# A change to a kernel

A Trainium2 kernel in Tile for eight cores. Each change is traced through the code before it is run; then its result is given, and at the end why.

## The inputs

From the reference program:

~~~python
kernel_name = 'mk_adj_resnorm_d1_adj_r2_eda5fe'
~~~

The reference program's inputs, by name, type and shape, before any split over the cores:

~~~text
x: bfloat16 [64, 128, 512]
adj: bfloat16 [64, 128, 128]
L0_gnn_n2e_q_w: bfloat16 [512, 512]
L0_gnn_n2e_q_b: bfloat16 [512]
L0_gnn_n2e_k_w: bfloat16 [512, 512]
L0_gnn_n2e_k_b: bfloat16 [512]
L0_gnn_n2e_v_w: bfloat16 [512, 512]
L0_gnn_n2e_v_b: bfloat16 [512]
L0_gnn_e2n_q_w: bfloat16 [512, 512]
L0_gnn_e2n_q_b: bfloat16 [512]
L0_gnn_e2n_k_w: bfloat16 [512, 512]
L0_gnn_e2n_k_b: bfloat16 [512]
L0_gnn_e2n_v_w: bfloat16 [512, 512]
L0_gnn_e2n_v_b: bfloat16 [512]
L0_gnn_norm1_g: bfloat16 [512]
L0_gnn_norm1_b: bfloat16 [512]
L0_gnn_norm2_g: bfloat16 [512]
L0_gnn_norm2_b: bfloat16 [512]
L0_gnn_norm3_g: bfloat16 [512]
L0_gnn_norm3_b: bfloat16 [512]
L0_gnn_ffn_w1: bfloat16 [2048, 512]
L0_gnn_ffn_b1: bfloat16 [2048]
L0_gnn_ffn_w2: bfloat16 [512, 2048]
L0_gnn_ffn_b2: bfloat16 [512]
~~~

## The kernel

This version passes the check below.

~~~python
from concourse import mybir
import concourse.bass as bass
import concourse.replica_groups as rg
from concourse.libnrt import PhysicalAddress
from concourse.masks import make_identity
BF = mybir.dt.bfloat16
F32 = mybir.dt.float32
ACT = mybir.ActivationFunctionType
OP = mybir.AluOpType
AX = mybir.AxisListType
ADD_MIN = None
NG = 8
P = 128
D = 512
H = 8
EPS = 1e-5
NEG = -1e30
T0 = 4
def input_shard_spec():
    ax = ("core_a", "core_b", "hbm")
    pre = "L0_gnn_"
    spec = {"x": (ax, None, None), "adj": (ax, None, None)}
    for nme in ("e2n_q_w", "e2n_k_w", "e2n_v_w"):
        spec[pre + nme] = (ax[:2], ax[2])
    spec[pre + "ffn_w1"] = (ax, None)
    spec[pre + "ffn_w2"] = (None, ax)
    spec[pre + "ffn_b1"] = (ax,)
    return spec
def kernel(tc, ins, outs):
    nc = tc.nc
    out = outs[0][:]
    W = {k[len("L0_gnn_"):]: v[:] for k, v in ins.items() if k.startswith("L0_gnn_")}
    x, adj = ins["x"][:], ins["adj"][:]
    import contextlib
    es = contextlib.ExitStack()
    with es:
        const = es.enter_context(tc.sbuf_pool(name="const", bufs=1))
        wp = es.enter_context(tc.sbuf_pool(name="wp", bufs=1))
        stg = es.enter_context(tc.sbuf_pool(name="stg", bufs=1))
        act = es.enter_context(tc.sbuf_pool(name="act", bufs=2))
        att = es.enter_context(tc.sbuf_pool(name="att", bufs=2))
        sml = es.enter_context(tc.sbuf_pool(name="sml", bufs=4))
        ps_s = es.enter_context(tc.psum_pool(name="ps_s", bufs=4))
        ps_t = es.enter_context(tc.psum_pool(name="ps_t", bufs=2))
        ps_m = es.enter_context(tc.psum_pool(name="ps_m", bufs=2))
        dram = es.enter_context(tc.tile_pool(name="dram", bufs=1, space=bass.MemoryType.DRAM))
        idb = const.tile([P, P], BF, name="idb")
        make_identity(nc, idb[:])
        warm = const.tile([P, 1], F32, name="warm")
        nc.vector.memset(warm[:], 0.0)
        wz = const.tile([P, D], BF, name="wz")
        nc.vector.memset(wz[:], 0.0)
        epst = const.tile([P, 1], F32, name="epst")
        nc.vector.memset(epst[:], EPS)
        mhalf = const.tile([P, 1], F32, name="mhalf")
        nc.gpsimd.memset(mhalf[:], -0.5)
        xn = const.tile([P, NG, D], BF, name="xn")
        xr = x.rearrange("g p f -> p g f")
        stage = act.tile([P, 16, D], BF, name="stage", tag="hT", bufs=1)
        def wsrc(name):
            return W[name].rearrange("(c p) i -> p c i", p=P)
        rowsA = ["n2e_q_b", "n2e_k_b"]
        rowsB = ["e2n_q_b", "e2n_k_b", "norm1_g", "norm1_b", "norm2_g", "norm2_b"]
        NA, NR = 8, 4 * 6 + 2 + 8
        NB = NR - NA
        vrowA = const.tile([NA, P], BF, name="vrowA")
        vrowB = att.tile([P, 4, P], BF, name="vrowB", tag="bb", bufs=1)[0:NB, 0, :]
        col = {}
        def load_rows(names, t, r0, base, eng):
            for nme in names:
                n = W[nme].shape[0] // P
                eng.dma_start(out=t[r0 - base:r0 - base + n, :], in_=W[nme].rearrange("(c p) -> c p", p=P))
                col[nme] = r0
                r0 += n
        bcn = ["n2e_v_b", "e2n_v_b", "norm2_g", "norm2_b", "ffn_b2", "norm3_g", "norm3_b"]
        bc = {nme: const.tile([P, D], BF, name="bc_" + nme) for nme in bcn}
        def load_bc(nme, eng):
            eng.dma_start(out=bc[nme][:], in_=W[nme].unsqueeze(0).to_broadcast([P, D]))
        xT = [const.tile([P, 4, D], BF, name=f"xT{h}") for h in range(2)]
        wT = {}
        for nme in ["n2e_q_w", "n2e_k_w", "n2e_v_w"]:
            wT[nme] = wp.tile([P, 4, D], BF, name="T_" + nme)
        WE, WF = 768, 2052
        mineE = wp.tile([P, WE], BF, name="mineE")
        mineF = wp.tile([P, WF], BF, name="mineF")
        allE = wp.tile([P, 8, WE], BF, name="allE")
        allF = wp.tile([P, 8, WF], BF, name="allF")
        raw = stage[:, 0:2, :].rearrange("p a (b f) -> p (a b) f", f=256)
        def load_T(dst, src):
            nc.sync.dma_start_transpose(out=dst, in_=src)
        xrows = x.rearrange("g p f -> (g p) f")
        load_rows(rowsA, vrowA, 0, 0, nc.scalar)
        load_rows(rowsB, vrowB, NA, NA, nc.gpsimd)
        adn = const.tile([P, NG, P], BF, name="adn")
        sE = stg.tile([P, 3, 256], BF, name="sE")
        load_T(xT[0][:, :, 0:256], xrows[0:256, :])
        load_T(wT["n2e_q_w"][:], W["n2e_q_w"])
        load_T(wT["n2e_k_w"][:], W["n2e_k_w"])
        ar = adj.rearrange("g p f -> p g f")
        nc.scalar.dma_start(out=adn[:, 0:2, :], in_=ar[:, 0:2, :])
        load_rows(["ffn_b1"], vrowB, NR - 2, NA, nc.scalar)
        load_bc("n2e_v_b", nc.sync)
        load_T(wT["n2e_v_w"][:], W["n2e_v_w"])
        load_T(xT[0][:, :, 256:512], xrows[256:512, :])
        nc.sync.dma_start(out=adn[:, 2:8, :], in_=ar[:, 2:8, :])
        load_T(raw, W["ffn_w1"])
        load_T(xT[1][:], xrows[512:1024, :])
        load_T(mineF[:, 1024:2048].rearrange("p (c o) -> p c o", c=2), W["ffn_w2"])
        for k, nme in enumerate(("e2n_k_w", "e2n_v_w", "e2n_q_w")):
            nc.sync.dma_start(out=sE[:, k, :], in_=W[nme])
        nc.sync.dma_start(out=xn[:, 0:4, :], in_=xr[:, 0:4, :])
        load_bc("e2n_v_b", nc.sync)
        PE, DVE, SCA, POOL, SP = (mybir.EngineType.PE, mybir.EngineType.DVE, mybir.EngineType.Activation, mybir.EngineType.Pool,
                                  mybir.EngineType.SP)
        evi = [0]
        def evac(dst, src):
            evi[0] += 1
            if evi[0] % 3 == 0:
                nc.scalar.activation(dst, src, ACT.Copy)
            else:
                nc.vector.tensor_copy(dst, src)
        vcol = const.tile([P, NR], F32, name="vcol")
        vcolb = const.tile([P, NR], BF, name="vcolb")
        def do_vcol(vrow, r0, n):
            pt = ps_t.tile([P, 8, P], BF, name="tp", tag="tp")
            nc.tensor.transpose(pt[:, 0, 0:n], vrow, idb[0:n, 0:n])
            nc.vector.tensor_copy(vcol[:, r0:r0 + n], pt[:, 0, 0:n])
            nc.vector.tensor_copy(vcolb[:, r0:r0 + n], pt[:, 0, 0:n])
        def vc(nme, c):
            k = col[nme] + c
            return vcol[:, k:k + 1]
        def w1_lhs(ic, f):
            return allF[:, f // 2, ic * 256 + (f % 2) * P:ic * 256 + (f % 2) * P + P]
        def w2_rhs(f):
            return allF[:, f // 2, 1024 + (f % 2) * D:1024 + (f % 2) * D + D]
        def k2_lhs(ic, oc):
            return allE[:, 2 * oc + ic // 2, (ic % 2) * 384:(ic % 2) * 384 + P]
        def v2_rhs(ic):
            return allE[:, ic // 2::2, (ic % 2) * 384 + P:(ic % 2) * 384 + 256]
        def q2_lhs(ic, oc):
            return allE[:, 2 * oc + ic // 2, (ic % 2) * 384 + 256:(ic % 2) * 384 + 384]
        def n2e_lhs(nme):
            return lambda ic, oc: wT[nme][:, ic, oc * P:(oc + 1) * P]
        mB = const.tile([P, NG, P], BF, name="mB")
        mBT = const.tile([P, NG, P], BF, name="mBT")
        r3 = const.tile([P, NG, D], BF, name="r3")
        b1r = const.tile([P, 8, 4], BF, name="b1r")
        b1c = const.tile([P, 16], F32, name="b1c")
        k2b = const.tile([P, 4], F32, name="k2b")
        v2b = const.tile([P, D], F32, name="v2b")
        cb2 = const.tile([P, D], BF, name="cb2")
        qT = [act.tile([P, 4, D], BF, name="qT", tag="qT") for h in range(2)]
        kT = [act.tile([P, 4, D], BF, name="kT", tag="kT") for h in range(2)]
        q2T = [act.tile([P, 4, D], BF, name="q2T", tag="q2T") for h in range(2)]
        k2T = [act.tile([P, 4, D], BF, name="k2T", tag="k2T") for h in range(2)]
        n1T = [act.tile([P, 4, D], BF, name="n1T", tag="n1T") for h in range(2)]
        n2T = [act.tile([P, 4, D], BF, name="n2T", tag="n2T") for h in range(2)]
        def do_masks(lo, hi):
            nc.vector.tensor_scalar(out=mB[:, lo:hi, :], in0=adn[:, lo:hi, :], scalar1=0.0, scalar2=NEG, op0=OP.is_le, op1=OP.mult)
            pt = ps_t.tile([P, NG, P], BF, name="tp", tag="tp")
            for g in range(lo, hi):
                nc.tensor.transpose(pt[:, g, :], mB[:, g, :], idb[:])
            nc.vector.tensor_copy(mBT[:, lo:hi, :], pt[:, lo:hi, :])
        def proj_units(dst, wt, src, bias, pr):
            ts = slice(pr * 256, pr * 256 + 256)
            def one(o2):
                pm = ps_m.tile([P, 2, 256], F32, name="mm", tag="mm")
                for k in range(2):
                    for ic in range(4):
                        nc.tensor.matmul(pm[:, k, :], lhsT=wt(ic, o2 * 2 + k), rhs=src[:, ic, ts],
                                         start=(ic == 0), stop=(ic == 3))
                for k in range(2):
                    nc.scalar.activation(dst[:, o2 * 2 + k, ts], pm[:, k, :], ACT.Identity, bias=bias(o2 * 2 + k))
            return [lambda o2=o2: one(o2) for o2 in range(2)]
        def e2n_bias():
            b0 = col["norm1_b"]
            bb = att.tile([P, 4, P], BF, name="bb", tag="bb", bufs=1)
            nc.gpsimd.tensor_copy(out=bb[:], in_=vcolb[:, b0:b0 + 4].unsqueeze(2).to_broadcast([P, 4, P]))
            def keys():
                pm = ps_m.tile([P, D], F32, name="mm", tag="mm")
                for oc in range(4):
                    for ic in range(4):
                        nc.tensor.matmul(pm[:, oc:oc + 1], lhsT=k2_lhs(ic, oc), rhs=vcolb[:, b0 + ic:b0 + ic + 1],
                                         start=(ic == 0), stop=(ic == 3))
                kb = col["e2n_k_b"]
                nc.vector.tensor_tensor(out=k2b[:], in0=pm[:, 0:4], in1=vcol[:, kb:kb + 4], op=OP.add)
            def values():
                pm = ps_m.tile([P, D], F32, name="mm", tag="mm")
                for ic in range(4):
                    nc.tensor.matmul(pm[:], lhsT=bb[:, ic, :], rhs=v2_rhs(ic), start=(ic == 0), stop=(ic == 3))
                nc.vector.tensor_tensor(out=v2b[:], in0=pm[:], in1=bc["e2n_v_b"][:], op=OP.add)
            return [keys, values]
        def e2n_gain(ic):
            kv = allE[:, ic // 2::2, (ic % 2) * 384:(ic % 2) * 384 + 256]
            nc.vector.tensor_scalar(out=kv, in0=kv, scalar1=vc("norm1_g", ic), scalar2=None, op0=OP.mult)
        def prep_E():
            pt = ps_t.tile([P, 8, P], BF, name="tp", tag="tp")
            for j in range(2):
                for k in range(3):
                    nc.tensor.transpose(pt[:, 3 * j + k, :], sE[:, k, j * P:(j + 1) * P], idb[:])
            nc.vector.tensor_copy(mineE[:], pt[:, 0:6, :].rearrange("p a b -> p (a b)"))
        def prep_F():
            b0, kb = col["norm2_b"], col["ffn_b1"]
            pm = ps_m.tile([P, D], F32, name="mm", tag="mm")
            for c in range(2):
                for ic in range(4):
                    nc.tensor.matmul(pm[:, c:c + 1], lhsT=raw[:, ic, c * P:(c + 1) * P],
                                     rhs=vcolb[:, b0 + ic:b0 + ic + 1], start=(ic == 0), stop=(ic == 3))
            b1 = sml.tile([P, 2], F32, name="b1", tag="b1")
            nc.vector.tensor_tensor(out=b1[:], in0=pm[:, 0:2], in1=vcol[:, kb:kb + 2], op=OP.add)
            nc.vector.tensor_copy(mineF[:, 2048:2050], b1[:])
            nc.vector.tensor_tensor(out=mineF[:, 2050:2052], in0=b1[:], in1=mineF[:, 2048:2050], op=OP.subtract)
            for ic in range(4):
                nc.vector.tensor_scalar(out=mineF[:, ic * 256:(ic + 1) * 256], in0=raw[:, ic, :],
                                        scalar1=vc("norm2_g", ic), scalar2=None, op0=OP.mult)
        class Att:
            def __init__(self, kind, g):
                self.kind, self.g = kind, g
                self.normed = False
                self.hf, self.gi = divmod(g, 4)
                self.ts = slice(self.gi * P, (self.gi + 1) * P)
                if kind == 1:
                    self.q, self.k, self.mask, self.wv, self.src = qT[self.hf], kT[self.hf], mBT, (lambda ic: wT["n2e_v_w"][:, ic, :]), xT[self.hf]
                else:
                    self.q, self.k, self.mask, self.wv, self.src = q2T[self.hf], k2T[self.hf], mB, v2_rhs, n1T[self.hf]
            def scores(self):
                self.sc = [ps_s.tile([P, 4, P], F32, name="sc", tag="sc") for _ in range(2)]
                self.nmx = sml.tile([P, H], F32, name="nmx", tag="nmx")
                self.sm = sml.tile([P, H], F32, name="sm", tag="sm")
                for a in range(2):
                    r = slice(64 * a, 64 * a + 64)
                    for c in range(4):
                        nc.tensor.matmul(self.sc[a][:, c, :], lhsT=self.q[r, c, self.ts], rhs=self.k[r, c, self.ts],
                                         start=True, stop=True)
            def maskmax(self, half):
                for c in (2 * half, 2 * half + 1):
                    for a in range(2):
                        h = 2 * c + a
                        nc.vector.tensor_tensor_reduce(out=self.sc[a][:, c, :], in0=self.sc[a][:, c, :],
                                                       in1=self.mask[:, self.g, :], scale=-0.125, scalar=3e38,
                                                       op0=OP.add, op1=OP.min, accum_out=self.nmx[:, h:h + 1])
            def vproj(self, pool, tag, plain=False):
                self.v = att.tile([P, D], BF, name="v", tag="v", bufs=3)
                pm = pool.tile([P, D], F32, name="pv", tag=tag)
                for ic in range(4):
                    nc.tensor.matmul(pm[:], lhsT=self.src[:, ic, self.ts], rhs=self.wv(ic),
                                     start=(ic == 0), stop=(ic == 3))
                self.xvt = xn[:, self.g, :]
                if plain:
                    nc.scalar.activation(self.v[:], pm[:], ACT.Copy)
                    self.xvt = r3[:, self.g, :]
                    nc.gpsimd.tensor_tensor(out=self.xvt, in0=xn[:, self.g, :], in1=bc["n2e_v_b"][:], op=OP.add)
                    return
                vb = bc["n2e_v_b"] if self.kind == 1 else v2b
                nc.vector.tensor_tensor(out=self.v[:], in0=pm[:], in1=vb[:], op=OP.add)
            def exp(self, a):
                if a == 0:
                    self.w = att.tile([P, 2, 4, P], BF, name="w", tag="w")
                for c in range(4):
                    h = 2 * c + a
                    nc.scalar.activation(self.w[:, a, c, :], self.sc[a][:, c, :], ACT.Exp, bias=self.nmx[:, h:h + 1],
                                         scale=-1.0, accum_out=self.sm[:, h:h + 1])
            def wtrans_dma(self):
                self.wt = att.tile([P, 2, 4, P], BF, name="wt", tag="wt")
                nc.sync.dma_start_transpose(out=self.wt[:].rearrange("p a c f -> p (a c) f"),
                                            in_=self.w[:].rearrange("p a c f -> p (a c f)"))
            def wtrans(self):
                self.pt = ps_t.tile([P, 2, 4, P], BF, name="tp", tag="tp")
                for a in range(2):
                    for c in range(4):
                        nc.tensor.transpose(self.pt[:, a, c, :], self.w[:, a, c, :], idb[:])
                self.wt = att.tile([P, 2, 4, P], BF, name="wt", tag="wt")
                nc.vector.tensor_copy(self.wt[:], self.pt[:])
            def recip(self):
                self.rs = sml.tile([P, H], F32, name="rs", tag="rs")
                nc.vector.reciprocal(self.rs[:], self.sm[:])
            def av(self, pool, tag):
                self.pav = pool.tile([P, H, 64], F32, name="av", tag=tag)
                for h in range(H):
                    nc.tensor.matmul(self.pav[:, h, :], lhsT=self.wt[:, h % 2, h // 2, :],
                                     rhs=self.v[:, h * 64:(h + 1) * 64], start=True, stop=True)
            def zmul(self):
                self.z = att.tile([P, D], F32, name="z", tag="z")
                nc.vector.tensor_tensor(out=self.z[:].rearrange("p (h d) -> p h d", h=H), in0=self.pav[:],
                                        in1=self.rs[:].unsqueeze(2).to_broadcast([P, H, 64]), op=OP.mult)
            def resid(self):
                nc.gpsimd.tensor_tensor(out=self.z[:], in0=self.z[:], in1=self.xvt, op=OP.add)
            def bn_stats(self):
                if self.normed:
                    return
                self.st = sml.tile([P, 6], F32, name="st", tag="st")
                nc.vector.bn_stats(self.st[:], self.z[:])
            def bn_aggr(self):
                if self.normed:
                    return
                self.normed = True
                self.mv = sml.tile([P, 2], F32, name="mv", tag="mv")
                self.rstd = sml.tile([P, 1], F32, name="rstd", tag="rstd")
                nc.vector.bn_aggr(self.mv[:], self.st[:])
                nc.gpsimd.tensor_scalar(out=self.rstd[:], in0=self.mv[:, 1:2], scalar1=EPS, scalar2=None, op0=OP.add)
                nc.gpsimd.tensor_tensor(out=self.rstd[:], in0=self.rstd[:], in1=mhalf[:], op=OP.pow)
            def apply(self):
                self.n = att.tile([P, D], BF, name="n1", tag="n1")
                nc.vector.tensor_scalar(out=self.n[:], in0=self.z[:], scalar1=self.mv[:, 0:1], scalar2=self.rstd[:],
                                        op0=OP.subtract, op1=OP.mult)
            def to_T(self, dma):
                dst = (n1T if self.kind == 1 else n2T)[self.hf][:, :, self.ts]
                if dma:
                    nc.sync.dma_start_transpose(out=dst, in_=self.n[:])
                    return
                pt = ps_t.tile([P, 4, P], BF, name="tp", tag="tp")
                for c in range(4):
                    nc.tensor.transpose(pt[:, c, :], self.n[:, c * P:(c + 1) * P], idb[:])
                nc.vector.tensor_copy(dst, pt[:])
            def mk_r3(self):
                if self.kind == 2:
                    g = self.g
                    nc.gpsimd.tensor_tensor(out=r3[:, g, :], in0=self.n[:], in1=bc["norm2_g"][:], op=OP.mult)
                    nc.gpsimd.tensor_tensor(out=r3[:, g, :], in0=r3[:, g, :], in1=cb2[:], op=OP.add)
        def ln_stats_act(z, mv, rstd):
            st = sml.tile([P, 6], F32, name="st", tag="st")
            nc.vector.bn_stats(st[:], z)
            nc.vector.bn_aggr(mv[:], st[:])
            sd = sml.tile([P, 1], F32, name="sd", tag="sd")
            nc.scalar.activation(sd[:], mv[:, 1:2], ACT.Sqrt, bias=epst[:])
            return sd
        def ln_stats(z, mv, rstd):
            st = sml.tile([P, 6], F32, name="st", tag="st")
            nc.vector.bn_stats(st[:], z)
            nc.vector.bn_aggr(mv[:], st[:])
            nc.gpsimd.tensor_scalar(out=rstd[:], in0=mv[:, 1:2], scalar1=EPS, scalar2=None, op0=OP.add)
            nc.gpsimd.tensor_tensor(out=rstd[:], in0=rstd[:], in1=mhalf[:], op=OP.pow)
        def ln(z, dst):
            mv = sml.tile([P, 2], F32, name="mv", tag="mv")
            rstd = sml.tile([P, 1], F32, name="rstd", tag="rstd")
            ln_stats(z, mv, rstd)
            nc.vector.tensor_scalar(out=dst, in0=z, scalar1=mv[:, 0:1], scalar2=rstd[:], op0=OP.subtract, op1=OP.mult)
        def run(units):
            for u in units:
                u()
        fq = []
        def fill(n):
            for _ in range(n):
                if fq:
                    fq.pop(0)()
        order = [(1, g) for g in range(NG)] + [(2, g) for g in range(NG)]
        jobs = [Att(k, g) for k, g in order]
        def J(i):
            return jobs[i] if 0 <= i < len(jobs) else None
        hTs = [None, None]
        def ffn1_units(hf, parts):
            hTs[hf] = act.tile([P, 16, D], BF, name="hT", tag="hT", bufs=1)
            def one(f, lo, hi):
                ts = slice(lo * P, hi * P)
                pool, tag = ((ps_m, "mm"), (ps_t, "tp"))[(f // 2 + hf) % 2]
                pm = pool.tile([P, 256], F32, name="mf", tag=tag)[:, 0:(hi - lo) * P]
                for ic in range(4):
                    nc.tensor.matmul(pm, lhsT=w1_lhs(ic, f), rhs=n2T[hf][:, ic, ts],
                                     start=(ic == 0), stop=(ic == 3))
                nc.scalar.activation(hTs[hf][:, f, ts], pm, ACT.Gelu, bias=b1c[:, f:f + 1])
            return [lambda f=f, lo=lo, hi=hi: one(f, lo, hi) for lo, hi in parts for f in range(16)]
        zf = [None] * NG
        def ffn2_units(g, pool, tag, ident):
            hf, gi = divmod(g, 4)
            st = {}
            def piece(q):
                if q == 0:
                    st["pm"] = pool.tile([P, D], F32, name="y", tag=tag)
                    if ident:
                        nc.tensor.matmul(st["pm"][:], lhsT=idb[:], rhs=r3[:, g, :], start=True, stop=False)
                for f in range(q * 4, q * 4 + 4):
                    nc.tensor.matmul(st["pm"][:], lhsT=hTs[hf][:, f, gi * P:(gi + 1) * P], rhs=w2_rhs(f),
                                     start=(f == 0 and not ident), stop=(f == 15))
                if q == 3 and ident:
                    zf[g] = st["pm"]
                elif q == 3:
                    zf[g] = att.tile([P, D], F32, name="zf", tag="zf", bufs=4)
                    nc.vector.tensor_tensor(out=zf[g][:], in0=st["pm"][:], in1=r3[:, g, :], op=OP.add)
            return [lambda q=q: piece(q) for q in range(4)]
        def slot(t, f1=1, f2=1):
            a, b, c, d = J(t), J(t - 1), J(t - 2), J(t - 3)
            dma = t >= T0
            if not dma:
                if a:
                    a.scores()
                if b:
                    b.exp(0)
                    b.exp(1)
                if a:
                    a.maskmax(0)
                if c:
                    c.av(ps_m, "mm")
                    c.zmul()
                    c.resid()
                if d:
                    d.apply()
                    d.mk_r3()
                if a:
                    a.vproj(ps_m, "mm", True)
                    a.maskmax(1)
                fill(f1)
                if c:
                    c.bn_stats()
                    c.bn_aggr()
                if d:
                    d.to_T(False)
                if b:
                    b.wtrans()
                    b.recip()
                fill(f2)
                return
            pool, tag = ps_t, "tp"
            if a:
                a.scores()
            if b:
                b.exp(0)
                b.exp(1)
                b.wtrans_dma()
            if a:
                a.maskmax(0)
            if d:
                d.bn_stats()
            if a:
                a.vproj(pool, tag)
            if d:
                d.bn_aggr()
            if a:
                a.maskmax(1)
            fill(f1)
            if c:
                c.av(pool, tag)
            if c:
                c.zmul()
                c.resid()
            if d:
                d.apply()
                d.to_T(True)
                d.mk_r3()
            if b:
                b.recip()
            fill(f2)
        def xb(g):
            nc.vector.tensor_tensor(out=xn[:, g, :], in0=xn[:, g, :], in1=bc["norm3_b"][:], op=OP.add)
        def groups(g):
            return [(1, 8, cc.sems[g])] if g < NG - 1 else [(1, 4, cc.sems[g]), (4, 8, cc.sems[NG + 2])]
        class Fin:
            def __init__(self, g):
                self.g = g
            def s1(self):
                g = self.g
                self.mv = sml.tile([P, 2], F32, name="mv", tag="mv")
                self.rstd = sml.tile([P, 1], F32, name="rstd", tag="rstd")
                if g < 7:
                    ln_stats(zf[g][:], self.mv, self.rstd)
                else:
                    self.sd = ln_stats_act(zf[g][:], self.mv, self.rstd)
            def s2(self):
                g = self.g
                n3 = att.tile([P, D], BF, name="n3", tag="n1")
                nc.vector.scalar_tensor_tensor(out=n3[:], in0=zf[g][:], scalar=self.mv[:, 0:1], in1=bc["norm3_g"][:],
                                               op0=OP.subtract, op1=OP.mult)
                if g >= 7:
                    nc.vector.reciprocal(self.rstd[:], self.sd[:])
                self.t = att.tile([P, D], BF, name="t", tag="t")
                nc.vector.scalar_tensor_tensor(out=self.t[:], in0=n3[:], scalar=self.rstd[:], in1=xn[:, g, :],
                                               op0=OP.mult, op1=OP.add)
                self.mv2 = sml.tile([P, 2], F32, name="mv2", tag="mv2")
                self.rstd2 = sml.tile([P, 1], F32, name="rstd2", tag="rstd2")
                if g < 7:
                    ln_stats(self.t[:], self.mv2, self.rstd2)
                else:
                    self.sd2 = ln_stats_act(self.t[:], self.mv2, self.rstd2)
            def s3(self):
                if self.g >= 7:
                    nc.vector.reciprocal(self.rstd2[:], self.sd2[:])
                nc.vector.tensor_scalar(out=r3[:, self.g, :], in0=self.t[:], scalar1=self.mv2[:, 0:1],
                                        scalar2=self.rstd2[:], op0=OP.subtract, op1=OP.mult)
            def s4(self):
                g = self.g
                y = r3[:, g, :]
                for arm in tc.SwitchCoreId([mybir.EngineType.Pool, mybir.EngineType.SP], n=128):
                    lg = arm.logical
                    r = lg % 8
                    base = lg - r
                    root = PhysicalAddress.from_phys(rg.logical_to_physical_core_id(base, arm.node_id_4), node_id=arm.node_id_4)
                    if r == 0:
                        nc.sync.dma_start(out=out[g], in_=y)
                        if g == 0:
                            cc.wait_entry_barrier(synchronizes=[recv[g][:]])
                        dst = out.rearrange("(r g) p f -> r g p f", g=NG)
                        for lo, hi, sem in groups(g):
                            tot = 0
                            for k in range(lo, hi):
                                ph = rg.logical_to_physical_core_id(base + k, arm.node_id_4)
                                tot += bin(rg.get_dma_mask_from_physical(ph, root.phys)).count("1")
                            cc.wait_inc(sem, tot, acquire=[recv[g][lo - 1:hi - 1]])
                            nc.sync.dma_start(out=dst[lo:hi, g], in_=recv[g][lo - 1:hi - 1])
                    else:
                        cc.remote_dma(recv[g][r - 1], y, remote_sem=[sem for lo, hi, sem in groups(g) if lo <= r < hi][0], pid=root.pnc, routing_id=root.rid,
                                      dma_engine_mask=rg.get_dma_mask_from_physical(arm.pa.phys, root.phys))
        recv = [dram.tile([7, P, D], BF, name=f"recv{g}") for g in range(NG)]
        with tc.collective(replica_groups=[list(range(8))], shared_outs=[allE[:], allF[:]] + [r[:] for r in recv],
                           sems=NG + 3) as cc, tc.manual_schedule(engines={PE, DVE, SCA, POOL, SP}):
            def qk(p):
                h, pr = divmod(p, 2)
                return (proj_units(qT[h], n2e_lhs("n2e_q_w"), xT[h], lambda c: vc("n2e_q_b", c), pr)
                        + proj_units(kT[h], n2e_lhs("n2e_k_w"), xT[h], lambda c: vc("n2e_k_b", c), pr))
            def qk2(p):
                h, pr = divmod(p, 2)
                return (proj_units(q2T[h], q2_lhs, xT[h], lambda c: vc("e2n_q_b", c), pr)
                        + proj_units(k2T[h], k2_lhs, n1T[h], lambda c: k2b[:, c:c + 1], pr))
            nc.scalar.activation(warm[:], warm[:], ACT.Exp)
            pw = ps_s.tile([P, D], F32, name="pw", tag="sc")
            for _ in range(8):
                nc.tensor.matmul(pw[:], lhsT=wz[:, 0:P], rhs=wz[:], start=True, stop=True)
            do_vcol(vrowA[:], 0, NA)
            u = qk(0)
            run(u[:2])
            do_masks(0, 2)
            run(u[2:])
            fq += qk(1)
            slot(0, 1, 1)
            do_masks(2, NG)
            prep_E()
            inc = cc.remote_dma_broadcast_einops(allE[:], mineE[:], remote_sem=cc.sems[NG], repeat="R p f -> S p R f")
            cc.wait_inc(cc.sems[NG], inc, acquire=[allE[:]])
            slot(1, 1, 1)
            fq += qk(2)
            do_vcol(vrowB, NA, NB)
            prep_F()
            inc = cc.remote_dma_broadcast_einops(allF[:], mineF[:], remote_sem=cc.sems[NG + 1], repeat="R p f -> S p R f")
            cc.wait_inc(cc.sems[NG + 1], inc, acquire=[allF[:]])
            slot(2, 1, 1)
            nc.sync.dma_start(out=xn[:, 4:8, :], in_=xr[:, 4:8, :])
            nc.sync.dma_start(out=b1r[:], in_=allF[:, :, 2048:2052])
            slot(3, 1, 1)
            fq += e2n_bias() + qk(3) + qk2(0)
            slot(4, 1, 2)
            e2n_gain(0)
            e2n_gain(1)
            load_bc("norm2_g", nc.sync)
            slot(5, 2, 2)
            e2n_gain(2)
            e2n_gain(3)
            nc.vector.tensor_tensor(out=b1c[:].rearrange("p (r c) -> p r c", c=2), in0=b1r[:, :, 0:2],
                                    in1=b1r[:, :, 2:4], op=OP.add)
            for p in range(4):
                if p < 3:
                    fq += qk2(p + 1)
                load_bc(bcn[3 + p], nc.sync)
                slot(6 + 2 * p)
                if p == 1:
                    nc.gpsimd.tensor_tensor(out=cb2[:], in0=bc["norm2_b"][:], in1=bc["ffn_b2"][:], op=OP.add)
                slot(7 + 2 * p)
            slot(14)
            fq += ffn1_units(0, ((0, 2), (2, 4)))
            fill(99)
            for g in range(4):
                xb(g)
                fq += ffn2_units(g, ps_m, "mm", False)
            fin = [Fin(g) for g in range(NG)]
            slot(15, 2, 1)
            slot(16, 4, 0)
            fin[0].s1()
            slot(17, 4, 0)
            fin[0].s2()
            fin[1].s1()
            slot(18, 5, 0)
            fin[0].s3()
            fin[0].s4()
            fin[1].s2()
            hu = ffn1_units(1, ((0, 2), (2, 3), (3, 4)))
            run(hu[:3])
            fin[2].s1()
            fin[1].s3()
            fin[1].s4()
            fin[2].s2()
            fin[3].s1()
            run(hu[3:6])
            fin[2].s3()
            fin[2].s4()
            fin[3].s2()
            run(hu[6:9])
            fin[3].s3()
            fin[3].s4()
            for g in range(4, NG):
                xb(g)
            run(hu[9:32])
            for g in range(4, NG):
                if g == 7:
                    run(hu[32:])
                run(ffn2_units(g, ps_s, "sc", True))
                fin[g].s1()
                fin[g].s2()
                fin[g].s3()
                fin[g].s4()
~~~

## The check

Each version is built for the chip and then run in the instruction-level simulator with its race detector on. The run must end, and the outputs must be finite and agree with the reference within bounds. A version can fail by a data race, a semaphore race, a deadlock, NaN or inf, wrong values, a read of memory that it has not written, or a refusal by the build. The simulator fills memory that was never written with NaN and refuses most reads of bytes that still belong to an earlier tile. Tile gives a tile its slot at its first write; tiles of one tag take their slots in the order in which the code first writes them, while other ready work may be reordered; a deadlock over slots is found when the kernel is built.

## Change 1, to the kernel above

~~~diff
--- before.py
+++ after.py
@@ -15,17 +15,9 @@
 H = 8
 EPS = 1e-5
 NEG = -1e30
-T0 = 4
 def input_shard_spec():
     ax = ("core_a", "core_b", "hbm")
-    pre = "L0_gnn_"
-    spec = {"x": (ax, None, None), "adj": (ax, None, None)}
-    for nme in ("e2n_q_w", "e2n_k_w", "e2n_v_w"):
-        spec[pre + nme] = (ax[:2], ax[2])
-    spec[pre + "ffn_w1"] = (ax, None)
-    spec[pre + "ffn_w2"] = (None, ax)
-    spec[pre + "ffn_b1"] = (ax,)
-    return spec
+    return {"x": (ax, None, None), "adj": (ax, None, None)}
 def kernel(tc, ins, outs):
     nc = tc.nc
     out = outs[0][:]
@@ -36,7 +28,6 @@
     with es:
         const = es.enter_context(tc.sbuf_pool(name="const", bufs=1))
         wp = es.enter_context(tc.sbuf_pool(name="wp", bufs=1))
-        stg = es.enter_context(tc.sbuf_pool(name="stg", bufs=1))
         act = es.enter_context(tc.sbuf_pool(name="act", bufs=2))
         att = es.enter_context(tc.sbuf_pool(name="att", bufs=2))
         sml = es.enter_context(tc.sbuf_pool(name="sml", bufs=4))
@@ -56,12 +47,9 @@
         nc.gpsimd.memset(mhalf[:], -0.5)
         xn = const.tile([P, NG, D], BF, name="xn")
         xr = x.rearrange("g p f -> p g f")
-        stage = act.tile([P, 16, D], BF, name="stage", tag="hT", bufs=1)
-        def wsrc(name):
-            return W[name].rearrange("(c p) i -> p c i", p=P)
         rowsA = ["n2e_q_b", "n2e_k_b"]
-        rowsB = ["e2n_q_b", "e2n_k_b", "norm1_g", "norm1_b", "norm2_g", "norm2_b"]
-        NA, NR = 8, 4 * 6 + 2 + 8
+        rowsB = ["e2n_q_b", "e2n_k_b", "norm1_g", "norm1_b", "norm2_g", "norm2_b", "ffn_b1"]
+        NA, NR = 8, 4 * 6 + 16 + 8
         NB = NR - NA
         vrowA = const.tile([NA, P], BF, name="vrowA")
         vrowB = att.tile([P, 4, P], BF, name="vrowB", tag="bb", bufs=1)[0:NB, 0, :]
@@ -80,45 +68,32 @@
         wT = {}
         for nme in ["n2e_q_w", "n2e_k_w", "n2e_v_w"]:
             wT[nme] = wp.tile([P, 4, D], BF, name="T_" + nme)
-        WE, WF = 768, 2052
-        mineE = wp.tile([P, WE], BF, name="mineE")
-        mineF = wp.tile([P, WF], BF, name="mineF")
-        allE = wp.tile([P, 8, WE], BF, name="allE")
-        allF = wp.tile([P, 8, WF], BF, name="allF")
-        raw = stage[:, 0:2, :].rearrange("p a (b f) -> p (a b) f", f=256)
+        wE = wp.tile([P, 4, 3, D], BF, name="wE")
+        w1T = wp.tile([P, 4, 2048], BF, name="w1T")
+        w2T = wp.tile([P, 16, D], BF, name="w2T")
         def load_T(dst, src):
             nc.sync.dma_start_transpose(out=dst, in_=src)
+        def load_E(k, nme):
+            load_T(wE[:, :, k, :], W[nme])
+        def load_w1(j):
+            load_T(w1T[:, :, j * 256:j * 256 + 256], W["ffn_w1"][j * 256:j * 256 + 256, :])
+        def load_w2(j):
+            load_T(w2T[:, j * 4:j * 4 + 4, :], W["ffn_w2"][:, j * 512:j * 512 + 512])
         xrows = x.rearrange("g p f -> (g p) f")
         load_rows(rowsA, vrowA, 0, 0, nc.scalar)
         load_rows(rowsB, vrowB, NA, NA, nc.gpsimd)
         adn = const.tile([P, NG, P], BF, name="adn")
-        sE = stg.tile([P, 3, 256], BF, name="sE")
         load_T(xT[0][:, :, 0:256], xrows[0:256, :])
         load_T(wT["n2e_q_w"][:], W["n2e_q_w"])
         load_T(wT["n2e_k_w"][:], W["n2e_k_w"])
         ar = adj.rearrange("g p f -> p g f")
         nc.scalar.dma_start(out=adn[:, 0:2, :], in_=ar[:, 0:2, :])
-        load_rows(["ffn_b1"], vrowB, NR - 2, NA, nc.scalar)
         load_bc("n2e_v_b", nc.sync)
         load_T(wT["n2e_v_w"][:], W["n2e_v_w"])
         load_T(xT[0][:, :, 256:512], xrows[256:512, :])
         nc.sync.dma_start(out=adn[:, 2:8, :], in_=ar[:, 2:8, :])
-        load_T(raw, W["ffn_w1"])
-        load_T(xT[1][:], xrows[512:1024, :])
-        load_T(mineF[:, 1024:2048].rearrange("p (c o) -> p c o", c=2), W["ffn_w2"])
-        for k, nme in enumerate(("e2n_k_w", "e2n_v_w", "e2n_q_w")):
-            nc.sync.dma_start(out=sE[:, k, :], in_=W[nme])
-        nc.sync.dma_start(out=xn[:, 0:4, :], in_=xr[:, 0:4, :])
-        load_bc("e2n_v_b", nc.sync)
         PE, DVE, SCA, POOL, SP = (mybir.EngineType.PE, mybir.EngineType.DVE, mybir.EngineType.Activation, mybir.EngineType.Pool,
                                   mybir.EngineType.SP)
-        evi = [0]
-        def evac(dst, src):
-            evi[0] += 1
-            if evi[0] % 3 == 0:
-                nc.scalar.activation(dst, src, ACT.Copy)
-            else:
-                nc.vector.tensor_copy(dst, src)
         vcol = const.tile([P, NR], F32, name="vcol")
         vcolb = const.tile([P, NR], BF, name="vcolb")
         def do_vcol(vrow, r0, n):
@@ -130,22 +105,20 @@
             k = col[nme] + c
             return vcol[:, k:k + 1]
         def w1_lhs(ic, f):
-            return allF[:, f // 2, ic * 256 + (f % 2) * P:ic * 256 + (f % 2) * P + P]
+            return w1T[:, ic, f * P:f * P + P]
         def w2_rhs(f):
-            return allF[:, f // 2, 1024 + (f % 2) * D:1024 + (f % 2) * D + D]
+            return w2T[:, f, :]
         def k2_lhs(ic, oc):
-            return allE[:, 2 * oc + ic // 2, (ic % 2) * 384:(ic % 2) * 384 + P]
+            return wE[:, ic, 0, oc * P:oc * P + P]
         def v2_rhs(ic):
-            return allE[:, ic // 2::2, (ic % 2) * 384 + P:(ic % 2) * 384 + 256]
+            return wE[:, ic, 1, :]
         def q2_lhs(ic, oc):
-            return allE[:, 2 * oc + ic // 2, (ic % 2) * 384 + 256:(ic % 2) * 384 + 384]
+            return wE[:, ic, 2, oc * P:oc * P + P]
         def n2e_lhs(nme):
             return lambda ic, oc: wT[nme][:, ic, oc * P:(oc + 1) * P]
         mB = const.tile([P, NG, P], BF, name="mB")
         mBT = const.tile([P, NG, P], BF, name="mBT")
         r3 = const.tile([P, NG, D], BF, name="r3")
-        b1r = const.tile([P, 8, 4], BF, name="b1r")
-        b1c = const.tile([P, 16], F32, name="b1c")
         k2b = const.tile([P, 4], F32, name="k2b")
         v2b = const.tile([P, D], F32, name="v2b")
         cb2 = const.tile([P, D], BF, name="cb2")
@@ -191,32 +164,15 @@
                 nc.vector.tensor_tensor(out=v2b[:], in0=pm[:], in1=bc["e2n_v_b"][:], op=OP.add)
             return [keys, values]
         def e2n_gain(ic):
-            kv = allE[:, ic // 2::2, (ic % 2) * 384:(ic % 2) * 384 + 256]
+            kv = wE[:, ic, 0:2, :]
             nc.vector.tensor_scalar(out=kv, in0=kv, scalar1=vc("norm1_g", ic), scalar2=None, op0=OP.mult)
-        def prep_E():
-            pt = ps_t.tile([P, 8, P], BF, name="tp", tag="tp")
-            for j in range(2):
-                for k in range(3):
-                    nc.tensor.transpose(pt[:, 3 * j + k, :], sE[:, k, j * P:(j + 1) * P], idb[:])
-            nc.vector.tensor_copy(mineE[:], pt[:, 0:6, :].rearrange("p a b -> p (a b)"))
-        def prep_F():
-            b0, kb = col["norm2_b"], col["ffn_b1"]
-            pm = ps_m.tile([P, D], F32, name="mm", tag="mm")
-            for c in range(2):
-                for ic in range(4):
-                    nc.tensor.matmul(pm[:, c:c + 1], lhsT=raw[:, ic, c * P:(c + 1) * P],
-                                     rhs=vcolb[:, b0 + ic:b0 + ic + 1], start=(ic == 0), stop=(ic == 3))
-            b1 = sml.tile([P, 2], F32, name="b1", tag="b1")
-            nc.vector.tensor_tensor(out=b1[:], in0=pm[:, 0:2], in1=vcol[:, kb:kb + 2], op=OP.add)
-            nc.vector.tensor_copy(mineF[:, 2048:2050], b1[:])
-            nc.vector.tensor_tensor(out=mineF[:, 2050:2052], in0=b1[:], in1=mineF[:, 2048:2050], op=OP.subtract)
-            for ic in range(4):
-                nc.vector.tensor_scalar(out=mineF[:, ic * 256:(ic + 1) * 256], in0=raw[:, ic, :],
-                                        scalar1=vc("norm2_g", ic), scalar2=None, op0=OP.mult)
+        def n2_affine(hf, lo, hi):
+            for c in range(4):
+                t = n2T[hf][:, c, lo * P:hi * P]
+                nc.vector.tensor_scalar(out=t, in0=t, scalar1=vc("norm2_g", c), scalar2=vc("norm2_b", c), op0=OP.mult, op1=OP.add)
         class Att:
             def __init__(self, kind, g):
                 self.kind, self.g = kind, g
-                self.normed = False
                 self.hf, self.gi = divmod(g, 4)
                 self.ts = slice(self.gi * P, (self.gi + 1) * P)
                 if kind == 1:
@@ -239,18 +195,12 @@
                         nc.vector.tensor_tensor_reduce(out=self.sc[a][:, c, :], in0=self.sc[a][:, c, :],
                                                        in1=self.mask[:, self.g, :], scale=-0.125, scalar=3e38,
                                                        op0=OP.add, op1=OP.min, accum_out=self.nmx[:, h:h + 1])
-            def vproj(self, pool, tag, plain=False):
+            def vproj(self, pool, tag):
                 self.v = att.tile([P, D], BF, name="v", tag="v", bufs=3)
                 pm = pool.tile([P, D], F32, name="pv", tag=tag)
                 for ic in range(4):
                     nc.tensor.matmul(pm[:], lhsT=self.src[:, ic, self.ts], rhs=self.wv(ic),
                                      start=(ic == 0), stop=(ic == 3))
-                self.xvt = xn[:, self.g, :]
-                if plain:
-                    nc.scalar.activation(self.v[:], pm[:], ACT.Copy)
-                    self.xvt = r3[:, self.g, :]
-                    nc.gpsimd.tensor_tensor(out=self.xvt, in0=xn[:, self.g, :], in1=bc["n2e_v_b"][:], op=OP.add)
-                    return
                 vb = bc["n2e_v_b"] if self.kind == 1 else v2b
                 nc.vector.tensor_tensor(out=self.v[:], in0=pm[:], in1=vb[:], op=OP.add)
             def exp(self, a):
@@ -260,17 +210,10 @@
                     h = 2 * c + a
                     nc.scalar.activation(self.w[:, a, c, :], self.sc[a][:, c, :], ACT.Exp, bias=self.nmx[:, h:h + 1],
                                          scale=-1.0, accum_out=self.sm[:, h:h + 1])
-            def wtrans_dma(self):
+            def wtrans(self):
                 self.wt = att.tile([P, 2, 4, P], BF, name="wt", tag="wt")
                 nc.sync.dma_start_transpose(out=self.wt[:].rearrange("p a c f -> p (a c) f"),
                                             in_=self.w[:].rearrange("p a c f -> p (a c f)"))
-            def wtrans(self):
-                self.pt = ps_t.tile([P, 2, 4, P], BF, name="tp", tag="tp")
-                for a in range(2):
-                    for c in range(4):
-                        nc.tensor.transpose(self.pt[:, a, c, :], self.w[:, a, c, :], idb[:])
-                self.wt = att.tile([P, 2, 4, P], BF, name="wt", tag="wt")
-                nc.vector.tensor_copy(self.wt[:], self.pt[:])
             def recip(self):
                 self.rs = sml.tile([P, H], F32, name="rs", tag="rs")
                 nc.vector.reciprocal(self.rs[:], self.sm[:])
@@ -284,16 +227,11 @@
                 nc.vector.tensor_tensor(out=self.z[:].rearrange("p (h d) -> p h d", h=H), in0=self.pav[:],
                                         in1=self.rs[:].unsqueeze(2).to_broadcast([P, H, 64]), op=OP.mult)
             def resid(self):
-                nc.gpsimd.tensor_tensor(out=self.z[:], in0=self.z[:], in1=self.xvt, op=OP.add)
+                nc.gpsimd.tensor_tensor(out=self.z[:], in0=self.z[:], in1=xn[:, self.g, :], op=OP.add)
             def bn_stats(self):
-                if self.normed:
-                    return
                 self.st = sml.tile([P, 6], F32, name="st", tag="st")
                 nc.vector.bn_stats(self.st[:], self.z[:])
             def bn_aggr(self):
-                if self.normed:
-                    return
-                self.normed = True
                 self.mv = sml.tile([P, 2], F32, name="mv", tag="mv")
                 self.rstd = sml.tile([P, 1], F32, name="rstd", tag="rstd")
                 nc.vector.bn_aggr(self.mv[:], self.st[:])
@@ -303,15 +241,9 @@
                 self.n = att.tile([P, D], BF, name="n1", tag="n1")
                 nc.vector.tensor_scalar(out=self.n[:], in0=self.z[:], scalar1=self.mv[:, 0:1], scalar2=self.rstd[:],
                                         op0=OP.subtract, op1=OP.mult)
-            def to_T(self, dma):
+            def to_T(self):
                 dst = (n1T if self.kind == 1 else n2T)[self.hf][:, :, self.ts]
-                if dma:
-                    nc.sync.dma_start_transpose(out=dst, in_=self.n[:])
-                    return
-                pt = ps_t.tile([P, 4, P], BF, name="tp", tag="tp")
-                for c in range(4):
-                    nc.tensor.transpose(pt[:, c, :], self.n[:, c * P:(c + 1) * P], idb[:])
-                nc.vector.tensor_copy(dst, pt[:])
+                nc.sync.dma_start_transpose(out=dst, in_=self.n[:])
             def mk_r3(self):
                 if self.kind == 2:
                     g = self.g
@@ -357,7 +289,7 @@
                 for ic in range(4):
                     nc.tensor.matmul(pm, lhsT=w1_lhs(ic, f), rhs=n2T[hf][:, ic, ts],
                                      start=(ic == 0), stop=(ic == 3))
-                nc.scalar.activation(hTs[hf][:, f, ts], pm, ACT.Gelu, bias=b1c[:, f:f + 1])
+                nc.scalar.activation(hTs[hf][:, f, ts], pm, ACT.Gelu, bias=vc("ffn_b1", f))
             return [lambda f=f, lo=lo, hi=hi: one(f, lo, hi) for lo, hi in parts for f in range(16)]
         zf = [None] * NG
         def ffn2_units(g, pool, tag, ident):
@@ -379,43 +311,13 @@
             return [lambda q=q: piece(q) for q in range(4)]
         def slot(t, f1=1, f2=1):
             a, b, c, d = J(t), J(t - 1), J(t - 2), J(t - 3)
-            dma = t >= T0
-            if not dma:
-                if a:
-                    a.scores()
-                if b:
-                    b.exp(0)
-                    b.exp(1)
-                if a:
-                    a.maskmax(0)
-                if c:
-                    c.av(ps_m, "mm")
-                    c.zmul()
-                    c.resid()
-                if d:
-                    d.apply()
-                    d.mk_r3()
-                if a:
-                    a.vproj(ps_m, "mm", True)
-                    a.maskmax(1)
-                fill(f1)
-                if c:
-                    c.bn_stats()
-                    c.bn_aggr()
-                if d:
-                    d.to_T(False)
-                if b:
-                    b.wtrans()
-                    b.recip()
-                fill(f2)
-                return
             pool, tag = ps_t, "tp"
             if a:
                 a.scores()
             if b:
                 b.exp(0)
                 b.exp(1)
-                b.wtrans_dma()
+                b.wtrans()
             if a:
                 a.maskmax(0)
             if d:
@@ -434,7 +336,7 @@
                 c.resid()
             if d:
                 d.apply()
-                d.to_T(True)
+                d.to_T()
                 d.mk_r3()
             if b:
                 b.recip()
@@ -442,7 +344,8 @@
         def xb(g):
             nc.vector.tensor_tensor(out=xn[:, g, :], in0=xn[:, g, :], in1=bc["norm3_b"][:], op=OP.add)
         def groups(g):
-            return [(1, 8, cc.sems[g])] if g < NG - 1 else [(1, 4, cc.sems[g]), (4, 8, cc.sems[NG + 2])]
+            cc = cch[0]
+            return [(1, 8, cc.sems[g])] if g < NG - 1 else [(1, 4, cc.sems[g]), (4, 8, cc.sems[NG])]
         class Fin:
             def __init__(self, g):
                 self.g = g
@@ -478,6 +381,7 @@
             def s4(self):
                 g = self.g
                 y = r3[:, g, :]
+                cc = cch[0]
                 for arm in tc.SwitchCoreId([mybir.EngineType.Pool, mybir.EngineType.SP], n=128):
                     lg = arm.logical
                     r = lg % 8
@@ -499,8 +403,8 @@
                         cc.remote_dma(recv[g][r - 1], y, remote_sem=[sem for lo, hi, sem in groups(g) if lo <= r < hi][0], pid=root.pnc, routing_id=root.rid,
                                       dma_engine_mask=rg.get_dma_mask_from_physical(arm.pa.phys, root.phys))
         recv = [dram.tile([7, P, D], BF, name=f"recv{g}") for g in range(NG)]
-        with tc.collective(replica_groups=[list(range(8))], shared_outs=[allE[:], allF[:]] + [r[:] for r in recv],
-                           sems=NG + 3) as cc, tc.manual_schedule(engines={PE, DVE, SCA, POOL, SP}):
+        cch = []
+        with tc.manual_schedule(engines={PE, DVE, SCA, POOL, SP}):
             def qk(p):
                 h, pr = divmod(p, 2)
                 return (proj_units(qT[h], n2e_lhs("n2e_q_w"), xT[h], lambda c: vc("n2e_q_b", c), pr)
@@ -519,42 +423,51 @@
             do_masks(0, 2)
             run(u[2:])
             fq += qk(1)
-            slot(0, 1, 1)
+            load_T(xT[1][:], xrows[512:1024, :])
+            nc.sync.dma_start(out=xn[:, 0:4, :], in_=xr[:, 0:4, :])
+            slot(0)
             do_masks(2, NG)
-            prep_E()
-            inc = cc.remote_dma_broadcast_einops(allE[:], mineE[:], remote_sem=cc.sems[NG], repeat="R p f -> S p R f")
-            cc.wait_inc(cc.sems[NG], inc, acquire=[allE[:]])
-            slot(1, 1, 1)
+            do_vcol(vrowB, NA, NB)
+            load_E(0, "e2n_k_w")
+            load_bc("e2n_v_b", nc.sync)
+            slot(1)
             fq += qk(2)
-            do_vcol(vrowB, NA, NB)
-            prep_F()
-            inc = cc.remote_dma_broadcast_einops(allF[:], mineF[:], remote_sem=cc.sems[NG + 1], repeat="R p f -> S p R f")
-            cc.wait_inc(cc.sems[NG + 1], inc, acquire=[allF[:]])
-            slot(2, 1, 1)
+            load_E(1, "e2n_v_w")
+            slot(2)
+            load_E(2, "e2n_q_w")
             nc.sync.dma_start(out=xn[:, 4:8, :], in_=xr[:, 4:8, :])
-            nc.sync.dma_start(out=b1r[:], in_=allF[:, :, 2048:2052])
-            slot(3, 1, 1)
+            slot(3)
             fq += e2n_bias() + qk(3) + qk2(0)
+            load_w1(0)
             slot(4, 1, 2)
             e2n_gain(0)
             e2n_gain(1)
-            load_bc("norm2_g", nc.sync)
+            load_w1(1)
             slot(5, 2, 2)
             e2n_gain(2)
             e2n_gain(3)
-            nc.vector.tensor_tensor(out=b1c[:].rearrange("p (r c) -> p r c", c=2), in0=b1r[:, :, 0:2],
-                                    in1=b1r[:, :, 2:4], op=OP.add)
             for p in range(4):
                 if p < 3:
                     fq += qk2(p + 1)
-                load_bc(bcn[3 + p], nc.sync)
+                load_bc(bcn[2 + p], nc.sync)
+                if p < 3:
+                    load_w1(2 + 2 * p)
                 slot(6 + 2 * p)
-                if p == 1:
+                if p == 2:
                     nc.gpsimd.tensor_tensor(out=cb2[:], in0=bc["norm2_b"][:], in1=bc["ffn_b2"][:], op=OP.add)
+                if p < 3:
+                    load_w1(3 + 2 * p)
+                else:
+                    load_bc(bcn[6], nc.sync)
                 slot(7 + 2 * p)
+            n2_affine(0, 0, 2)
             slot(14)
-            fq += ffn1_units(0, ((0, 2), (2, 4)))
-            fill(99)
+            for j in range(4):
+                load_w2(j)
+            u = ffn1_units(0, ((0, 2), (2, 4)))
+            run(u[:12])
+            n2_affine(0, 2, 4)
+            run(u[12:])
             for g in range(4):
                 xb(g)
                 fq += ffn2_units(g, ps_m, "mm", False)
@@ -567,8 +480,13 @@
             fin[1].s1()
             slot(18, 5, 0)
             fin[0].s3()
+            fin[1].s2()
+            n2_affine(1, 0, 2)
+            n2_affine(1, 2, 4)
+        with tc.collective(replica_groups=[list(range(8))], shared_outs=[r[:] for r in recv], sems=NG + 1) as cc, \
+                tc.manual_schedule(engines={PE, DVE, SCA, POOL, SP}):
+            cch.append(cc)
             fin[0].s4()
-            fin[1].s2()
             hu = ffn1_units(1, ((0, 2), (2, 3), (3, 4)))
             run(hu[:3])
             fin[2].s1()
~~~

### Trace

1. Hunks in order.
 - Spec: the e2n and ffn weights and `ffn_b1` are no longer sharded. `T0`, `stg`, `stage`, `raw`, `sE`, `mineE/F`, `allE/F`, `b1r`, `b1c` and `evac` go.
 - `rowsB` gains `ffn_b1`; NR becomes 48, NB 40.
 - New `wE` [P,4,3,512], `w1T` [P,4,2048], `w2T` [P,16,512], with `load_E/w1/w2` on SP. The lhs/rhs helpers index them.
 - `prep_E/F` go; `n2_affine` on DVE is added.
 - `Att` loses `plain`, `normed` and the PE transposes; `slot` keeps only the DMA-transpose branch on tag "tp".
 - Gelu bias becomes `vc("ffn_b1", f)`.
 - The collective opens late with 9 semaphores; `groups` and `s4` take `cc` from `cch[0]`.
 - Main body: loads move, `cb2` moves to p == 2, and ffn1 runs directly.

2. Space. New weights take 12288 + 16384 + 16384 = 45056 B per partition. Removed are 1536 (`mineE`) + 4104 (`mineF`) + 12288 (`allE`) + 32832 (`allF`) + 1536 (`sE`) = 52296 B. `vcol/vcolb` grow by 14*6 = 84 B. The total shrinks. "hT" still exists through `ffn1_units`. PSUM stays at 4+2+2 = 8 banks, one tile of at most 2 KiB each.

3. Vector columns. `load_rows(rowsB, vrowB, 8, 8, ...)`: six names of 4 rows fill 8..31, and `ffn_b1` with 2048/128 = 16 rows fills 32..47. `vrowB` has 40 partitions, the transpose takes `idb[0:40, 0:40]`, and columns 8..47 are written. Does `vc("ffn_b1", 15)` overrun? It is column 47 of 48. The later `bb` tile shares the one-slot tag, but `do_vcol(vrowB...)` reads it before slot 1, and `e2n_bias` is called after slot 3.

4. Weight layouts. `load_T(wE[:, :, k, :], W[nme])` puts W[o, c*128+p] at [p,c,o]; `k2_lhs(ic, oc)` reads [P,128] with input channel on partitions, as matmul wants. k = 0,1,2 is k, v, q, matching the helpers. `load_w1(j)` takes 256 rows into `w1T[:, :, j*256:...]`; calls are 0, 1, then 2..7 over p = 0..2, so all eight. `load_w2(j)` takes columns j*512..+511 into chunks 4j..4j+3, and `w2_rhs(f)` reads chunk f. Destinations are 2-byte SBUF, issued from SP, as the Trainium skill's DMA page requires. The source of `load_w2` is a column slice with contiguous 1024-byte rows; `xT[0][:, :, 0:256]` already shows a strided destination. No printed line refuses it.

5. Fill queue, since `fill(99)` is gone. qk(1) gives 4, and slots 0 and 1 pop 2 each: 0. qk(2) gives 4, slots 2 and 3: 0. Then 2+4+4 = 10; slot 4 pops 3, slot 5 pops 4: 3 left. p=0 adds 4, slots 6 and 7 pop 4: 3; likewise p=1 and p=2. p=3 adds none: 1 after slot 12, 0 after slot 13. Nothing is stranded or run out of order. The sixteen ffn2 pieces go in slots 15..18 as 3+4+4+5, so hT's first holder is finished before `hu`.

6. Gain order. Does a bias matmul see already scaled weights? Slot 4 pops `keys`, `values` and one qk(3) unit; `e2n_gain(0)` comes after slot 4. Unscaled for the bias, as required. `k2T` units first run in slot 6, after all gains. Their rhs `n1T` for groups 0,1 comes from `to_T` in slots 3 and 4. qk2(3) needs jobs 6,7, transposed in slots 9 and 10; its k units run in slots 12 and 13.

7. Early slots on the single branch. Job 0: v and scores in slot 0, exp and `wtrans` in slot 1, `av`/`zmul`/`resid` in slot 2, `bn_stats`, `bn_aggr`, `apply`, `to_T` in slot 3. With `normed` gone each job gets its stats exactly once. Slots: z (2) holds jobs t-2 and t-3; v (3) holds three jobs; wt (2) holds jobs t-1 and t-2. On "tp" (2), `vproj` is evacuated by DVE before `av` needs more. The value bias now goes into v itself, and `resid` adds plain xn; softmax rows sum to one after `zmul`, so this equals the former addition through r3.

8. Is xn present in time? Groups 0..3 are issued before slot 0 and first read in slot 2; groups 4..7 are issued before slot 3 and read from slot 6. `xT[1]` precedes qk(2). `e2n_v_b` precedes slot 1 and is read in slot 4.

9. Row constants. `bcn[2+p]`: norm2_g, norm2_b, ffn_b2, norm3_g, then `bcn[6]` norm3_b. `cb2` is formed between slots 10 and 11, after ffn_b2's load. Does `mk_r3` need it earlier? Kind 2 first reaches d in slot 11 (J(8)), right after. `xb` uses norm3_b after slot 14.

10. FFN affine. W1 is now unscaled and b1 raw, so n2T must carry gain and bias. `n2_affine(0,0,2)` after slot 13 covers jobs 8, 9 (to_T in slots 11, 12). `(0,2,4)` covers jobs 10, 11 (slots 13, 14) before `run(u[12:])`; units 0..11 touch only groups 0,1. Half 1 is done after slot 18, where job 15 is transposed. Each column is scaled once. `mk_r3` reads `self.n`, so r3 does not get the affine twice. Both pointer scalars are fp32; the operand is an exact in-place overlap in SBUF.

11. Transposes and collective. All transposes issue from SP, one stream, and none follows the opening of the collective, so the remote-write hazard of the Trainium skill's hang page shrinks. Semaphores 0..8: `groups(7)` uses sems[7] and sems[8]; the others 0..6. Each wait has its own semaphore. `cch.append(cc)` precedes the first `s4`.

12. Entry barrier. The removed broadcasts and their `wait_inc` came before any send to the root. Can a sender now write `recv[0]` before the root is ready? The root calls `cc.wait_entry_barrier(synchronizes=[recv[g][:]])` at g == 0; on the sender's arm `remote_dma` stands without a visible wait. Its internal handling is not printed. `recv` is in `shared_outs` and no earlier use of its bytes is visible, so no printed line shows a conflict.

13. Tail. `fin[1].s2()` moves before `fin[0].s4()`; it writes n3, t and stats, while s4 reads `r3[:,0,:]`. "t" has two slots, and fin[0]'s t was consumed in `s3`.

14. Weighing: layouts, counts, slots and first reads all close. The riskiest new access is the first `remote_dma` into `recv[0]` with the broadcasts gone; the listing in `shared_outs` is the printed line that covers it. The forecast is a pass, with that unseen sender-side wait as the residual doubt.

Verdict before the run: it passes the check (chance of passing: 80 in 100).

### Result

The version passed the check.

## Why change 1 passed

A near version read memory that it had not written, or went out of bounds:

~~~text
concourse.bass_interp.WorkerFailure: Worker process crashed during simulation: 1 (exit code 1), 2 (exit code 1), 3 (exit code 1), 4 (exit code 1), 5 (exit code 1), 6 (exit code 1), 7 (exit code 1), 8 (exit code 1)
Worker 1 raised RuntimeError: Attempt to read data for sbuf tensor bc_ffn_b2_140 (id: 18) accessed memory that's uninitialized
(The other workers' errors are in this exception's `raised`, and on stderr.)
~~~

From that version to this one:

~~~diff
--- before.py
+++ after.py
@@ -454,5 +454,5 @@
                     load_w1(2 + 2 * p)
                 slot(6 + 2 * p)
-                if p == 1:
+                if p == 2:
                     nc.gpsimd.tensor_tensor(out=cb2[:], in0=bc["norm2_b"][:], in1=bc["ffn_b2"][:], op=OP.add)
                 if p < 3:
~~~

It could most easily have broken at the combined row constant `cb2`. In the loop the loads are now `load_bc(bcn[2 + p], nc.sync)`, and `bcn` starts with "n2e_v_b" and "e2n_v_b". So p = 0 loads norm2_g, p = 1 norm2_b, p = 2 ffn_b2. The sum of norm2_b and ffn_b2 therefore may be traced only after the load of p = 2. `if p == 2:` puts it after `slot(10)`. The first reader is `mk_r3` for the first kind-2 job, J(8), which is `d` in slot 11, so the sum is also early enough.

The near version differs only in `if p == 1:`. It traced the sum after `slot(8)`, when no line had yet written `bc["ffn_b2"]`. Its message names that tile: "bc_ffn_b2_140" "accessed memory that's uninitialized". Tile tracks a dependency on accesses already traced, so a later load cannot feed an earlier read.

In the kernel before the change `p == 1` was right, because `bcn[3 + p]` loaded ffn_b2 there and norm2_g before `slot(5)`. The rule comes from the code's order; the message confirms it. What the near version would return on a chip is not run.

The trace in hindsight. The forecast was right. Step 9 decided it: `bcn[2+p]` listed by p, `cb2` between slots 10 and 11, the first reader J(8) in slot 11. Recounted, all three hold. 

Step 12 rested on left-out lines, the internals of the collective; step 14 then named that access as the riskiest, while the near version's failure lay at step 9's place. The pass settles, for the simulator, step 12's doubt about the first send into `recv[0]` and step 4's about the transposed loads of column slices. The removed `cc.wait_inc` calls themselves held no engine: each declared a count, and later accesses of the buffers in `acquire=`, among others, wait for it.

To carry over. When a change shifts the index of loads spread over a loop, as from `bcn[3 + p]` to `bcn[2 + p]`, list which buffer each trip loads and check that every consumer tied to a trip number is traced after its last operand's load and before its own first reader.
